# A change to a kernel

A Trainium2 kernel in raw Bass. Each change is traced through the code before it is run; then its result is given, and at the end why.

## The inputs

From the reference program:

~~~python
kernel_name = 'mk_flamingo_gated_d2_seqx_r8_65da0b'
~~~

The reference program's inputs, by name, type and shape:

~~~text
x: float32 [32, 64, 256]
ctx_2048: float32 [32, 64, 256]
mask_Bx2048x2048_ff0: float32 [32, 256, 256]
mask_BxS2_bk0: bool [32, 64]
g_xattn: float32 [2]
g_ffn: float32 [2]
L0_xattn_Wq: float32 [64, 64]
L0_xattn_bq: float32 [64]
L0_xattn_Wk: float32 [64, 64]
L0_xattn_bk: float32 [64]
L0_xattn_Wv: float32 [64, 64]
L0_xattn_bv: float32 [64]
L0_ffn_router_w: float32 [8, 256]
L0_ffn_gate_w: float32 [8, 512, 256]
L0_ffn_up_w: float32 [8, 512, 256]
L0_ffn_down_w: float32 [8, 256, 512]
L1_ffn_gate_up_proj: float32 [4, 256, 512]
L1_ffn_down_proj: float32 [4, 256, 256]
~~~

## The kernel

This version passes the check below. Parts that the changes do not touch are left out, as marked.

~~~python
from contextlib import ExitStack
import concourse.bass as bass
from concourse import mybir
F32 = mybir.dt.float32
BF16 = mybir.dt.bfloat16
F16 = mybir.dt.float16
U8 = mybir.dt.uint8
ALU = mybir.AluOpType
ACT = mybir.ActivationFunctionType
AX = mybir.AxisListType
B, S, D = 32, 64, 256
P = 128
NPAIR = B * S // P
H, DH = 8, 8
NE, NI = 8, 512
# ... lines 16 to 18 left out
KT = D // P
IB = NI // P
IB1 = NI1 // P
UNITS = 2 * NE
N_UNITS = ROUNDS * UNITS
FT = 4 * S
FIRST = 5
TAIL_STEP = B + 1
# ... lines 27 to 32 stand in the diff
G_UNSCALE = 1.0 / (W_SCALE * X_SCALE)
P_SCALE = 4096.0
HIGH = 3.0e38
class Steps:
    def __init__(self, eng, sem):
        self.eng, self.sem, self.n = eng, sem, 0
    def link(self, instruction):
        self.n += 1
        instruction.then_inc(self.sem, 1)
        self.eng.wait_ge(self.sem, self.n)
def build(nc, A, out):
    ctx = ExitStack()
    def sb(name, shape, dt):
        return ctx.enter_context(nc.sbuf_tensor(name, shape, dt))
    def sem(name):
        return ctx.enter_context(nc.semaphore(name))
    x_d = A["x"].rearrange("(p b) s d -> (b s) p d", b=2)
    ctx_d = A["ctx_2048"].rearrange("(p b) s d -> p (b s) d", b=2)
    mask_d = A["mask_Bx2048x2048_ff0"].rearrange("b (t n) m -> b n t m", t=2)
# ... lines 52 to 58 stand in the diff
        x_res = sb("x_res", [P, NPAIR, D], F32)
        stats = sb("stats", [P, 6], F32)
        mean_var = sb("mean_var", [P, NPAIR, 2], F32)
        rstd = sb("rstd", [P, NPAIR], F32)
        mv2 = sb("mv2", [P, 2], F32)
        ve2 = sb("ve2", [P, 1], F32)
        rstd2 = sb("rstd2", [P, 1], F32)
# ... lines 66 to 73 left out
        psY = ctx.enter_context(nc.psum_tensor("psY", [P, 2, 512], F32))
        ps1 = ctx.enter_context(nc.psum_tensor("ps1", [P, 2, 256], F32))
        psT = ctx.enter_context(nc.psum_tensor("psT", [P, 512], F32))
        psV = ctx.enter_context(nc.psum_tensor("psV", [P, 512], F32))
        psM = ctx.enter_context(nc.psum_tensor("psM", [P, 512], F32))
        bd = sb("bd", [P, P], F32)
        names = """x01_loaded ln01_in pow01_done stacks_set bias_set bias_turned biasT_ready x_loaded
            small_loaded stage0_loaded stage1_loaded stage2_loaded ctx0_loaded ctx1_loaded
# ... lines 82 to 88 stand in the diff
            sp_apart d0_loaded d1_loaded dw_split xt3_done ctxT_done sc_done sc_masked
            c_exp pT_ready pT_done read_done xn4T xn4_hi xn4_split cx0_loaded cx1_loaded d_gate
            d_tanh d_mul d_hi d_split d_down d_yevac d_yT d_out xn3_ready xn3T cxT
            mask_m_loaded bd_ready""".split()
        s = {n: sem(n) for n in names}
        w_gu = sb("w_gu", [P, 2, NE, 2, KT, NI], F16)
        w_dn = sb("w_dn", [P, 2, NE, IB, D], F16)
        w_rt = sb("w_rt", [P, KT, 2 * NE], F16)
        xT = sb("xT", [P, 2, 2, KT, FT], F16)
        wb = sb("wb", [P, 2, TILE], F32)
        early = ExitStack()
        def eb(name, shape, dt):
            return early.enter_context(nc.sbuf_tensor(name, shape, dt))
# ... lines 102 to 109 stand in the diff
        qk32 = eb("qk32", [P, 2, D], F32)
        rem = eb("rem", [P, 2, D], F32)
        parts = eb("parts", [P, 2, 3, D], BF16)
        v_parts = eb("v_parts", [P, 2, 2, 2 * H, VC], BF16)
        mask_in = eb("mask_in", [P, 2, 2, 256], F32)
        stage_t = eb("stage", [P, 3, 1024], F32)
        q_stack = eb("q_stack", [P, 2, 2, 2, 4, D], BF16)
# ... lines 117 to 124 stand in the diff
        lg = eb("lg", [P, NE], F32)
        lmax = eb("lmax", [P, 1], F32)
        pe_ = eb("probs", [P, NE], F32)
        lsum = eb("lsum", [P, 1], F32)
        gt = eb("gt", [P, NE, NE], F32)
# ... lines 130 to 135 stand in the diff
        early.close()
        late = ExitStack()
        def lb(name, shape, dt):
            return late.enter_context(nc.sbuf_tensor(name, shape, dt))
        d_gu = lb("d_gu", [P, 2, NE1, KT, 2 * NI1], F16)
        d_dn = lb("d_dn", [P, 2, NE1, IB1, D], F16)
        d_st = lb("d_st", [P, 2, 1536], F32)
        m_u8 = lb("m_u8", [P, NPAIR, P], U8)
        mm = lb("mm", [P, 2, P], F32)
# ... lines 145 to 171 left out
        STACK_DMAS = 2 * 6
        def weight_part(e, m, k, part):
            if m < 2:
# ... lines 175 to 187 stand in the diff
        steps = range(LATE_START + ROUNDS + 1)
        @block.sync
        def _(sp):
            sp.dma_start(x_res[:, 0:2, :], x_d[:, 0:2, :]).then_inc(s["x01_loaded"], 16)
            for w in range(3):
                sp.dma_start(stage_w[0:S, w, :].rearrange("o (b c) -> o b c", b=2),
                             w_in[w].unsqueeze(1).broadcast_to([S, 2, S])).then_inc(s["small_loaded"], 16)
# ... lines 195 to 207 left out
            def load_weight_stage(e, m):
                if e == NE:
                    return
                if e:
                    sp.wait_ge(s["wgrp_T"], 6 * (e - 1) + 2 * (m + 1))
                if m < 2:
                    src = A[("L0_ffn_gate_w", "L0_ffn_up_w")[m]][e].rearrange("(t p) h -> p t h", p=P)
                    dst = stage[m].rearrange("p (t h) -> p t h", t=IB)
                else:
                    src = A["L0_ffn_down_w"][e].rearrange("(t p) i -> p t i", p=P)
                    dst = stage[m].rearrange("p (t i) -> p t i", t=2)
                sp.dma_start(dst, src).then_inc(s[f"stage{m}_loaded"], 16)
            def load_mask(b, slot):
                sp.dma_start(mask_in[:, slot, :, :], mask_d[b]).then_inc(s[f"mask{slot}_loaded"], 16)
            def store_parts(par, q):
# ... lines 223 to 245 stand in the diff
                if e >= 2:
                    sp.wait_ge(s["dw_split"], 4 * (e - 1))
                sp.dma_start(d_st[:, e % 2, 0:1024].rearrange("p (t i) -> p t i", t=KT),
                             A["L1_ffn_gate_up_proj"][e].rearrange("(t p) i -> p t i", p=P)
                             ).then_inc(s[f"d{e % 2}_loaded"], 16)
                sp.dma_start(d_st[:, e % 2, 1024:1536].rearrange("p (t h) -> p t h", t=IB1),
                             A["L1_ffn_down_proj"][e].rearrange("(t p) h -> p t h", p=P)
                             ).then_inc(s[f"d{e % 2}_loaded"], 16)
            def load_late_ctx(j):
                if j >= 2:
                    sp.wait_ge(s["read_done"], j - 1)
                sp.dma_start(ctx2[:, j % 2, :, :], A["ctx_2048"].rearrange("(j u b) s d -> j (b s) u d", u=2, b=2)[j]
                             ).then_inc(s[f"cx{j % 2}_loaded"], 16)
            def open_late():
                sp.wait_ge(s["w_ready"], NPAIR)
                sp.wait_ge(s["parts_stored"], 16 * NPAIR)
                for slot in range(2):
                    sp.wait_ge(s[f"stack{slot}_loaded"], STACK_DMAS * 16 * (NPAIR // 2))
                    sp.wait_ge(s[f"ctx{slot}_loaded"], 16 * (NPAIR // 2))
                    sp.wait_ge(s[f"mask{slot}_loaded"], 16 * (B // 2))
# ... lines 266 to 291 stand in the diff
                    for e in range(3):
                        load_late_weights(e)
# ... lines 294 to 301 left out
            load_mask(0, 0)
            load_mask(1, 1)
            sp.dma_start(x_res[:, 2:16, :], x_d[:, 2:16, :]).then_inc(s["x_loaded"], 16)
# ... lines 305 to 311 stand in the diff
            for m in range(3):
                load_weight_stage(0, m)
# ... lines 314 to 317 left out
        def _(pool):
            st = Steps(pool, s["pool_step"])
            def cut_qk(q, first):
                remain = rem[:, :, :]
                if first:
                    pool.wait_ge(s["qk_copied"], 2 * q + 2)
                    pool.wait_ge(s["parts_stored"], 16 * q)
                    st.link(pool.tensor_copy(parts[:, :, 0, :], qk32[:, :, :]))
                    st.link(pool.tensor_tensor(remain, qk32[:, :, :], parts[:, :, 0, :], ALU.subtract))
                else:
                    st.link(pool.tensor_copy(parts[:, :, 1, :], remain))
                    pool.tensor_tensor(parts[:, :, 2, :], remain, parts[:, :, 1, :], ALU.subtract
                                       ).then_inc(s["qk_split"], 1)
            def cut_v(par, q):
# ... lines 332 to 334 left out
                dst = [v_parts[:, par, :, :, DH * c:DH * c + DH] for c in range(3)]
                st.link(pool.tensor_copy(dst[0], v))
                st.link(pool.tensor_tensor(remain, v, dst[0], ALU.subtract))
                st.link(pool.tensor_copy(dst[1], remain))
                pool.tensor_tensor(dst[2], remain, dst[1], ALU.subtract).then_inc(s["v_split"], 1)
            pool.sem_inc(s["w_split"], 2)
            pool.memset(ident[:, :], 0.0).then_inc(s["zeroed"], 1)
            pool.memset(minus_half[:, :], -0.5).then_inc(s["consts_ready"], 1)
            pool.memset(w_bd[:, :, :], 0.0).then_inc(s["consts_ready"], 1)
# ... lines 344 to 351 stand in the diff
            pool.memset(v_parts[:, :, :, :, :], 1.0).then_inc(s["stacks_set"], 1)
            for first in (True, False):
                cut_qk(0, first)
            pool.wait_ge(s["stacks_set"], 2)
            cut_v(0, 0)
            for first in (True, False):
# ... lines 358 to 368 stand in the diff
            def pow1():
                pool.wait_ge(s["ln_in"], 1)
# ... lines 371 to 374 left out
            def w_parts(e, m, k):
# ... lines 376 to 379 left out
                pool.tensor_tensor(weight_part(e, m, k, 1), wb[:, k, :], weight_part(e, m, k, 0), ALU.subtract
                                   ).then_inc(s["w_split"], 1)
            def h_low(u):
# ... lines 383 to 388 stand in the diff
            def late_low(j):
                pool.wait_ge(s["d_hi"], j + 1)
                pool.tensor_tensor(d_hp[:, 1, :], d_h, d_hp[:, 0, :], ALU.subtract).then_inc(s["d_split"], 1)
            def step(n):
                q, tail = n // 2, tail_pair(n)
# ... lines 394 to 399 stand in the diff
                        w_parts(n, hp, 0)
                    if ja is not None and hp == 0:
# ... lines 402 to 405 left out
                        late_pow(ja, 1)
                    if tail is not None and n % 2 == 0 and hp == 2:
# ... lines 408 to 419 stand in the diff
        def _(act):
            act.sem_inc(s["w_copied"], 2)
            act.wait_ge(s["small_loaded"], 16 * N_SMALL)
            act.activation(gates[:, :], gate_in[:, :], ACT.Tanh).then_inc(s["gates_ready"], 1)
            for w in range(2):
                act.activation(bias_turn[:, w, :].rearrange("p (i b h) -> p b h i", b=2, h=4),
# ... lines 426 to 432 stand in the diff
                    src = psM[rows, w * S:w * S + S]
                    if w < 2:
                        src = src.rearrange("p (h i) -> p h i", h=4)
                        dst = w_bd[rows, w, :].rearrange("p (i b h) -> p b h i", b=2, h=4)[:, b2]
                    else:
                        dst = w_bd[rows, w, S * b2:S * b2 + S]
                    act.activation(dst, src, ACT.Copy).then_inc(s["bias_ready"], 1)
            def w_copy(e, m, k):
# ... lines 441 to 443 left out
                act.activation(wb[:, k, :], (psG, psU)[k][:, :], ACT.Copy, scale=W_SCALE).then_inc(s["w_copied"], 1)
            def copy_qk(n):
                act.wait_ge(s["qk_projected"], n + 1)
                act.wait_ge(s["qk_split"], n)
                act.activation(qk32[:, 0, :], psM[:, 0:D], ACT.Identity, scale=DH ** -0.5,
                               bias=bias_qs[:, 0:1]).then_inc(s["qk_copied"], 1)
                act.activation(qk32[:, 1, :], psM[:, D:2 * D], ACT.Identity,
                               bias=bias_qk[:, 1:2]).then_inc(s["qk_copied"], 1)
# ... lines 452 to 467 stand in the diff
                act.wait_ge(s["xn2T_ready"], q + 1)
                if tile >= 2:
                    act.wait_ge(s["up_ready"], UNITS * (tile - 1))
                at = q % 2 * P
                act.activation(xT[:, tile % 2, 0, :, at:at + P], psM[:, 0:2 * P].rearrange("p (k t) -> p k t", k=KT),
                               ACT.Copy, scale=X_SCALE).then_inc(s["xt_hi"], 1)
# ... lines 474 to 477 left out
            def unit_tanh(u):
                act.wait_ge(s["gate_ready"], u + 1)
                act.activation(th, psG[:, :], ACT.Tanh, scale=0.5 * G_UNSCALE).then_inc(s["tanh_done"], 1)
# ... lines 481 to 496 left out
            def late_tanh(j):
                act.wait_ge(s["d_gate"], j + 1)
                act.activation(d_th, ps1[:, :, :].rearrange("p a b -> p (a b)"), ACT.Tanh,
                               scale=0.5 * G_UNSCALE).then_inc(s["d_tanh"], 1)
# ... lines 501 to 511 left out
            def step(n):
                q, tail = n // 2, tail_pair(n)
                ja, jb = late_at(n)
                for i in range(8):
                    g, hp, half = 8 * n + i, i // 2, i % 2
# ... lines 517 to 534 left out
                    else:
# ... lines 536 to 542 left out
                        if jb is not None and hp == 1:
# ... lines 544 to 554 stand in the diff
        @block.tensor
        def _(pe):
            def mm(out_, lhsT, rhs, start=True, stop=True, shares_bank=False):
                return pe.matmul(out_, lhsT, rhs, start=start, stop=stop, skip_group_check=shares_bank)
# ... lines 559 to 565 stand in the diff
            for w in range(2):
                pe.transpose(psV[:, w:w + 1], bias_turn[:, w, :], ident[0:1, 0:1]).then_inc(s["biasT_ready"], 1)
            for k in range(KT):
                last = pe.transpose(psY[:, 0, k * NE:k * NE + NE], rt_in[:, k * P:k * P + P], ident[0:NE, 0:NE])
            last.then_inc(s["router_T"], 1)
            def weight_transposes(e, m, k):
                pe.wait_ge(s[f"stage{m}_loaded"], 16 * e + 16)
# ... lines 573 to 577 left out
                for i in range(4):
                    if m < 2:
                        src = stage[m].rearrange("p (t h) -> p t h", t=IB)[:, i, k * P:k * P + P]
                    else:
                        src = stage[2].rearrange("p (t i) -> p t i", t=2)[
                            :, i % 2, (2 * k + i // 2) * P:(2 * k + i // 2) * P + P]
                    last = pe.transpose(bank[:, i * P:i * P + P], src, ident[:, :])
                last.then_inc(s["wgrp_T"], 1)
            def project_qk(par, q):
                pe.wait_ge(s["xn_ready"], q + 1)
                pe.wait_ge(s[f"ctx{par}_loaded"], 16 * (q // 2 + 1))
                mm(psM[:, 0:D], w_bd[:, 0, :], xn[:, :])
                mm(psM[:, D:2 * D], w_bd[:, 1, :], ctx_in[:, par, :]).then_inc(s["qk_projected"], 1)
            def project_v(par, q):
                for t in range(2):
                    last = mm(psM[:, t * P:t * P + P], ctx_in[:, par, t * P:t * P + P], w_bd[:, 2, :])
                last.then_inc(s["v_projected"], 1)
            def scores(g):
                n, i = g // H, g % H
# ... lines 597 to 629 stand in the diff
                pe.wait_ge(s["on_ready"], 2 * pair + 2)
                for nt in range(2):
                    last = pe.transpose(square(nt), on[:, nt, :], ident[:, :])
                last.then_inc(s["onT_ready"], 1)
            def turn_xn2(pair):
                pe.wait_ge(s["xn2_ready"], pair + 1)
                for k in range(KT):
                    last = pe.transpose(square(k), xn[:, k * P:k * P + P], ident[:, :])
                last.then_inc(s["xn2T_ready"], 1)
            def router(q):
                at, tp = slice(q % 2 * P, q % 2 * P + P), q // 2 % 2
# ... lines 641 to 643 left out
                for k in range(KT):
                    last = mm(psM[:, 0:NE], xT[:, tp, 1, k, at], w_rt[:, k, 0:NE], start=False, stop=(k == KT - 1))
                last.then_inc(s["router_done"], 1)
            def unit_in(u, bank, which, done):
                tile, e, ip = u // UNITS, u % UNITS // 2, u % 2
                for ib in range(2):
                    i0 = (2 * ip + ib) * P
                    j = 0
                    for kt in range(KT):
                        for wp, xp in ((0, 0), (1, 0), (0, 1)):
                            last = mm(bank[:, ib * FT:ib * FT + FT], w_gu[:, wp, e, which, kt, i0:i0 + P],
# ... lines 655 to 731 left out
            def late_place(ja, jb, hp, place):
                at = (hp, place)
                if ja is not None:
# ... lines 735 to 750 left out
                    elif at == (3, 0):
                        pe.wait_ge(s["pT_done"], ja + 1)
                        for u in range(2):
                            last = mm(psV[:, u * D:u * D + D], pT[:, u, :], ctx2[:, ja % 2, u, :])
# ... lines 755 to 759 left out
                if jb is not None:
# ... lines 761 to 773 left out
                    elif at == (3, 1):
                        pe.wait_ge(s["d_yevac"], jb + 1)
                        for u in range(2):
                            for hb in range(2):
                                at2 = (u * 2 + hb) * P
                                last = pe.transpose(psT[:, at2:at2 + P], d_yT[:, hb, u * P:u * P + P], ident[:, :])
                        last.then_inc(s["d_yT"], 1)
            def step(n):
                q, tail = n // 2, tail_pair(n)
                ja, jb = late_at(n)
                copies = 6 * min(n, NE)
                for i in range(8):
# ... lines 786 to 798 stand in the diff
                            unit_gate(u0, copies)
                        else:
# ... lines 801 to 821 stand in the diff
                            pe.wait_ge(s["v_copied"], q + 2)
                        project_qk(q % 2, q + 2)
                    if half == 0:
# ... lines 825 to 831 left out
        def _(dve):
# ... lines 833 to 846 left out
            def norm1(q):
# ... lines 848 to 852 left out
                dve.tensor_scalar(xn[:, :], x_res[:, q, :], mean_var[:, q, 0:1], rstd[:, q:q + 1],
                                  ALU.subtract, ALU.mult).then_inc(s["xn_ready"], 1)
            def bias_to_v(q):
                dve.wait_ge(s["v_projected"], q + 1)
                dve.wait_ge(s["qk_split"], q + 1)
                dve.wait_ge(s["v_split"], q)
                vps = psM[:, 0:2 * P].rearrange("p (t c) -> p t c", t=2)
                dve.tensor_tensor(rem[:, :, P:2 * P], vps, bias_v[:, :].unsqueeze(1).broadcast_to([P, 2, P]),
                                  ALU.add).then_inc(s["v_copied"], 1)
            def maxima(g):
                n, i = g // H, g % H
                if i == 0:
                    dve.wait_ge(s[f"mask{n % 2}_loaded"], 16 * (n // 2 + 1))
# ... lines 866 to 880 stand in the diff
                dve.wait_ge(s["pv_done"], 8 * n + 8)
                pv = psV[:, 0:2 * H * VC].rearrange("p (g c) -> p g c", c=VC)
                dve.tensor_reduce(o_sum[:, :, :, :].rearrange("p t h d -> p (t h) d"),
                                  pv[:, :, 0:3 * DH].rearrange("p g (c d) -> p g d c", c=3), AX.X, ALU.add)
                dve.reciprocal(o_rec[:, :, :].rearrange("p t h -> p (t h)"), pv[:, :, 3 * DH]
                               ).then_inc(s["pv_evac"], 1)
                dve.wait_ge(s["pv_evac"], n + 1)
                st.link(dve.tensor_scalar(o_rec[:, :, :], o_rec[:, :, :], gates[:, 0:1], None, ALU.mult))
                dve.tensor_tensor(on[:, :, 64 * b2:64 * b2 + 64].rearrange("p t (h d) -> p t h d", d=DH),
                                  o_sum[:, :, :, :], o_rec[:, :, :].unsqueeze(3).broadcast_to([P, 2, H, DH]),
                                  ALU.mult).then_inc(s["on_ready"], 1)
# ... lines 892 to 904 left out
            def x_low(q):
                dve.wait_ge(s["xt_hi"], q + 1)
                at, tp = q % 2 * P, q // 2 % 2
# ... lines 908 to 948 left out
            def add_expert(eg, t):
                tile, e = eg // NE, eg % NE
                row = 2 * tile + t
                dve.wait_ge(s["down_done"], 4 * eg + 4)
                dve.wait_ge(s["w_ready"], 2 * tile + 2)
                if e:
                    dve.wait_ge(s["y_used"], 2 * eg - 1 + t)
                dve.scalar_tensor_tensor(out=x_res[:, row, :], in0=psY[:, eg % 2, t * D:t * D + D],
                                         scalar=tokw[:, row * NE + e:row * NE + e + 1], in1=x_res[:, row, :],
                                         op0=ALU.mult, op1=ALU.add).then_inc(s["y_used"], 1)
            norm1(0)
            dve.wait_ge(s["small_loaded"], 16 * N_SMALL)
            bias_to_v(0)
# ... lines 962 to 968 stand in the diff
                st.link(dve.scalar_tensor_tensor(out=w_rt[:, k, NE:2 * NE], in0=psY[:, 0, k * NE:k * NE + NE],
                                                 scalar=W_SCALE, in1=w_rt[:, k, 0:NE], op0=ALU.mult,
                                                 op1=ALU.subtract))
            def late_cut(e):
                dve.wait_ge(s[f"d{e % 2}_loaded"], 32 * (e // 2 + 1))
                g_in = d_st[:, e % 2, 0:1024].rearrange("p (t i) -> p t i", t=KT)
                d_in = d_st[:, e % 2, 1024:1536].rearrange("p (t i) -> p t i", t=IB1)
                for src, dst in ((g_in, d_gu), (d_in, d_dn)):
                    st.link(dve.tensor_scalar(dst[:, 0, e, :, :], src, W_SCALE, None, ALU.mult))
                    dve.scalar_tensor_tensor(out=dst[:, 1, e, :, :], in0=src, scalar=W_SCALE, in1=dst[:, 0, e, :, :],
                                             op0=ALU.mult, op1=ALU.subtract).then_inc(s["dw_split"], 2)
# ... lines 980 to 1017 left out
            def late_x_low(j):
                dve.wait_ge(s["xn4_hi"], 2 * j + 2)
                for u in range(2):
                    for k in range(KT):
                        at = (u * KT + k) * P
# ... lines 1023 to 1026 left out
            def late_mul(j):
# ... lines 1028 to 1032 left out
                dve.scalar_tensor_tensor(out=d_h, in0=psT[:, :], scalar=0.5 * G_UNSCALE * G_UNSCALE,
                                         in1=d_ga, op0=ALU.mult, op1=ALU.mult).then_inc(s["d_mul"], 1)
            def late_out(j):
# ... lines 1036 to 1038 left out
                dve.tensor_tensor(xo[:, :, :], psT[:, :].rearrange("p (u h) -> p u h", u=2), x_res[:, 2 * j:2 * j + 2, :],
                                  ALU.add).then_inc(s["d_out"], 1)
            def step(n):
                q, tail = n // 2, tail_pair(n)
                ja, jb = late_at(n)
                for i in range(8):
                    g, hp, half = 8 * n + i, i // 2, i % 2
# ... lines 1046 to 1052 stand in the diff
                        if e == 0:
                            dve.wait_ge(s["mask_m_loaded"], 16)
                            st.link(dve.tensor_scalar(dy_gate[:, :], gates[:, 3:4], 1.0 / W_SCALE, None, ALU.mult))
# ... lines 1056 to 1059 left out
                            late_masks(ja)
                        if jb is not None and hp == 1:
# ... lines 1062 to 1069 stand in the diff
                            up_mul(u1)
                    else:
# ... lines 1072 to 1098 stand in the diff
                            late_norm(ja, 0)
                        if ja is not None and hp == 3:
# ... lines 1101 to 1127 left out
~~~

## The check

Each version is built for the chip and then run in the instruction-level simulator with its race detector on. The run must end, and the outputs must be finite and agree with the reference within bounds. A version can fail by a data race, a semaphore race, a deadlock, NaN or inf, wrong values, a read of memory that it has not written, or a refusal by the build. The simulator fills memory that was never written with NaN and refuses most reads of bytes that still belong to an earlier tile.

## Change 1, to the kernel above

~~~diff
--- before.py
+++ after.py
@@ -27,6 +27,7 @@
 VC = 3 * DH + 1
 EPS = 1e-5
 LATE_START = 4 * ROUNDS + 3
+LOW_ON_POOL = 8 * B
 CUT_STEP = {TAIL_STEP: {3: 0}, TAIL_STEP + 1: {0: 1, 1: 2, 2: 3}}
 W_SCALE = 64.0
 X_SCALE = 256.0
@@ -52,7 +53,6 @@
     part_d = nc.dram_tensor("part_scratch", (2, 2, 3, P, D), BF16, kind="Internal").ap()
     with ctx:
         ident = sb("ident", [P, P], F32)
-        ident_b = sb("ident_b", [P, P], BF16)
         minus_half = sb("minus_half", [P, NPAIR], F32)
         gates = sb("gates", [P, 4], F32)
         gate_in = sb("gate_in", [P, 4], F32)
@@ -82,7 +82,7 @@
             mask0_loaded mask1_loaded parts_stored stack0_loaded out_stored consts_ready zeroed gates_ready
             v_copied x1_done lg_done y_used x3_done d_upT wst_T router_T wgrp_T w_copied
             w_split bias_ready ln_in pow_done xn_ready qk_projected v_projected qk_copied w_hi
-            qk_split v_split scores_done max_done exp_done p_turned stack1_loaded phi_done plo_done pv_done
+            qk_split v_split scores_done max_done exp_done p_turned0 p_turned1 p_turned2 stack1_loaded phi_done plo_done plo_pool pv_done
             pv_evac on_ready onT_ready xn2_ready xn2T_ready xt_hi xt_split router_done
             logits_done route_exp w_ready gate_ready up_ready tanh_done
             gate_used up_used h_hi h_split down_done dve_step pool_step
@@ -102,8 +102,6 @@
         w_bd = eb("w_bd", [P, 3, P], F32)
         bias_qk = eb("bias_qk", [P, 2], F32)
         bias_qs = eb("bias_qs", [P, 1], F32)
-        bias_row = eb("bias_row", [1, 2, S], F32)
-        bias_turn = eb("bias_turn", [1, 2, P], F32)
         bias_v = eb("bias_v", [P, P], F32)
         tri = eb("tri", [P, NE, NE], F32)
         ctx_in = eb("ctx_in", [P, 2, D], F32)
@@ -117,8 +115,8 @@
         k_stack = eb("k_stack", [P, 2, 2, 4, D], BF16)
         low_max = eb("low_max", [P, 2 * H], F32)
         p32 = eb("p32", [P, 2, 2, 256], F32)
-        p_hi = eb("p_hi", [P, 2, 2, 256], F16)
-        p_lo = eb("p_lo", [P, 2, 2, 256], F16)
+        p_parts = eb("p_parts", [P, 3, 2, 2, 256], F16)
+        p_turn = eb("p_turn", [P, 3, 2, 2, 2, P], F16)
         o_sum = eb("o_sum", [P, 2, H, DH], F32)
         o_rec = eb("o_rec", [P, 2, H], F32)
         on = eb("on", [P, 2, P], F32)
@@ -130,6 +128,9 @@
         ge = eb("ge", [P, NE, NE], F32)
         excl = eb("excl", [P, NE], F32)
         keep = eb("keep", [P, NE], F32)
+        p_flat = p32[0:1, :, :, :].rearrange("p a b n -> p (a b n)")
+        bias_row = p_flat[:, 3 * P:4 * P].rearrange("p (w n) -> p w n", w=2)
+        bias_turn = p_flat[:, 4 * P:6 * P].rearrange("p (w n) -> p w n", w=2)
         stage_w = p32[:, :, :, :].rearrange("p a b n -> p (a b n)")[:, 0:3 * P].rearrange("p (w c) -> p w c", w=3)
         stage = [stage_t[:, m, :] for m in range(3)]
         rt_in = on[0:NE, :, :].rearrange("p t c -> p (t c)")
@@ -175,13 +176,21 @@
                 return w_gu[:, part, e, m, k, :]
             return w_dn[:, part, e, 2 * k:2 * k + 2, :].rearrange("p t h -> p (t h)")
         def unit_at(n, hp, lag):
-            u = 4 * (n - FIRST) + hp - lag
+            u = 4 * (n - FIRST) + hp - 1 - lag
             return u if 0 <= u < N_UNITS else None
         def expert_after(u):
             return u // 2 if u is not None and u % 2 else None
         def tail_pair(n):
             q = n // 2 - 1 if n % 2 == 0 else (n - 3) // 2
             return q if 0 <= q < NPAIR else None
+        def score_bank(g):
+            return (ps1[:, :, :], psT[:, :].rearrange("p (t m) -> p t m", t=2))[g % 2]
+        def turned(g):
+            return s[f"p_turned{g % 3}"], 16 * (g // 3 + 1)
+        def low_done(g):
+            if g < LOW_ON_POOL:
+                return s["plo_done"], g + 1
+            return s["plo_pool"], g - LOW_ON_POOL + 1
         def late_at(n):
             j = n - LATE_START
             return (j if 0 <= j < ROUNDS else None), (j - 1 if 0 < j <= ROUNDS else None)
@@ -223,23 +232,24 @@
                 sp.wait_ge(s["qk_split"], q + 1)
                 sp.dma_start(part_d[par].rearrange("w c r n -> r w c n"),
                              parts[:, :, :, :]).then_inc(s["parts_stored"], 16)
-            def load_stacks(par, q):
+            def load_stacks(par, q, piece):
                 sp.wait_ge(s["parts_stored"], 16 * (q + 1))
-                for hh in range(2):
-                    lo, hi = 64 * hh, 64 * hh + 64
-                    src = [[part_d[par, w, c].rearrange("(g d r) n -> g d (r n)", g=2, d=DH)[hh]
-                            for c in range(3)] for w in range(2)]
-                    for i in range(2):
-                        sp.dma_start(
-                            q_stack[lo + 24 * i:lo + 24 * i + 24, par, hh, :, :, :].rearrange("r b h n -> r (b h n)"),
-                            src[0][i].unsqueeze(1).broadcast_to([DH, 3, 2048])
-                        ).then_inc(s[f"stack{par}_loaded"], 16)
-                        sp.dma_start(
-                            k_stack[lo + 24 * i:lo + 24 * i + 24, par, :, :, :].rearrange("r b h n -> r (b h n)"),
-                            part_d[par, 1].rearrange("c (g d r) n -> g d c (r n)", g=2, d=DH)[hh]
-                        ).then_inc(s[f"stack{par}_loaded"], 16)
+                hh, i = piece // 2, piece % 2
+                lo = 64 * hh
+                src = [[part_d[par, w, c].rearrange("(g d r) n -> g d (r n)", g=2, d=DH)[hh]
+                        for c in range(3)] for w in range(2)]
+                sp.dma_start(
+                    q_stack[lo + 24 * i:lo + 24 * i + 24, par, hh, :, :, :].rearrange("r b h n -> r (b h n)"),
+                    src[0][i].unsqueeze(1).broadcast_to([DH, 3, 2048])
+                ).then_inc(s[f"stack{par}_loaded"], 16)
+                sp.dma_start(
+                    k_stack[lo + 24 * i:lo + 24 * i + 24, par, :, :, :].rearrange("r b h n -> r (b h n)"),
+                    part_d[par, 1].rearrange("c (g d r) n -> g d c (r n)", g=2, d=DH)[hh]
+                ).then_inc(s[f"stack{par}_loaded"], 16)
+                if i == 0:
                     sp.dma_start(q_stack[lo + 48:lo + 56, par, hh, :, :, :].rearrange("r b h n -> r (b h n)"),
                                  src[0][2]).then_inc(s[f"stack{par}_loaded"], 16)
+                else:
                     sp.dma_start(k_stack[lo + 48:lo + 56, par, :, :, :].rearrange("r b h n -> r (b h n)"),
                                  src[1][0]).then_inc(s[f"stack{par}_loaded"], 16)
             def load_late_weights(e):
@@ -266,26 +276,38 @@
                 sp.dma_start(m_u8[:, :, :],
                              A["mask_BxS2_bk0"].rearrange("(q p b) s -> q p (b s)", q=1, b=2).broadcast_to([P, NPAIR, P])
                              ).then_inc(s["mask_m_loaded"], 16)
+            def turn(g):
+                sem, count = low_done(g)
+                sp.wait_ge(s["phi_done"], g + 1)
+                sp.wait_ge(sem, count)
+                if g >= 3:
+                    sp.wait_ge(s["pv_done"], g - 2)
+                sem, count = turned(g)
+                sp.dma_start(p_turn[:, g % 3, :, :, :, :].rearrange("p a t m n -> p (a t m) n"),
+                             p_parts[:, g % 3, :, :, :].rearrange("p a t m -> p (a t m)"), transpose=True
+                             ).then_inc(sem, 16)
             def step(n):
                 q, par = n // 2, n // 2 % 2
                 ja, jb = late_at(n)
-                if n % 2 == 0 and q + 1 < NPAIR:
-                    sp.wait_ge(s["scores_done"], 8 * n)
-                    load_stacks(1 - par, q + 1)
-                    if q + 3 < NPAIR:
+                even = n % 2 == 0
+                for i in range(8):
+                    g = 8 * n + i
+                    if 1 <= g <= 8 * B:
+                        turn(g - 1)
+                    if i == 0 and 1 <= n and n + 1 < B:
+                        sp.wait_ge(s["max_done"], 16 * n)
+                        load_mask(n + 1, (n + 1) % 2)
+                    if even and i == 1 and 1 <= q and q + 1 < NPAIR:
+                        sp.wait_ge(s[f"stack{1 - par}_loaded"], STACK_DMAS * 16 * ((q + 1) // 2))
+                        store_parts(1 - par, q + 1)
+                    if even and i == 2 and q + 3 < NPAIR:
                         sp.wait_ge(s["v_projected"], q + 2)
                         sp.dma_start(ctx_in[:, 1 - par, :], ctx_d[q + 3]).then_inc(s[f"ctx{1 - par}_loaded"], 16)
-                if n < NE:
-                    load_weight_stage(n + 1, 0)
-                    load_weight_stage(n + 1, 1)
-                if n % 2 == 1 and q + 2 < NPAIR:
-                    sp.wait_ge(s[f"stack{par}_loaded"], STACK_DMAS * 16 * (q // 2 + 1))
-                    store_parts(par, q + 2)
-                if n + 2 < B:
-                    sp.wait_ge(s["max_done"], 16 * (n + 1))
-                    load_mask(n + 2, n % 2)
-                if n < NE:
-                    load_weight_stage(n + 1, 2)
+                    if even and 3 <= i < 7 and q + 1 < NPAIR:
+                        sp.wait_ge(s["scores_done"], 8 * n)
+                        load_stacks(1 - par, q + 1, i - 3)
+                    if n < NE and i in (2, 4, 6):
+                        load_weight_stage(n + 1, i // 2 - 1)
                 if n == TAIL_STEP:
                     open_late()
                     load_late_ctx(0)
@@ -305,7 +327,8 @@
             store_parts(0, 0)
             sp.wait_ge(s["stacks_set"], 2)
             sp.wait_ge(s["dve_step"], 1)
-            load_stacks(0, 0)
+            for piece in range(4):
+                load_stacks(0, 0, piece)
             store_parts(1, 1)
             sp.wait_ge(s["v_projected"], 1)
             sp.dma_start(ctx_in[:, 0, :], ctx_d[2]).then_inc(s["ctx0_loaded"], 16)
@@ -344,8 +367,6 @@
             pool.wait_ge(s["zeroed"], 1)
             pool.affine_select(out=ident[:, :], in_=ident[:, :], compare_op=ALU.not_equal, fill=1.0,
                                base=0, pattern=[[-1, P]], channel_multiplier=1).then_inc(s["consts_ready"], 1)
-            pool.wait_ge(s["consts_ready"], 3)
-            pool.tensor_copy(ident_b[:, :], ident[:, :]).then_inc(s["consts_ready"], 1)
             pool.wait_ge(s["ln01_in"], 1)
             pool.tensor_tensor(rstd[:, 0:2], rstd[:, 0:2], minus_half[:, 0:2], ALU.pow).then_inc(s["pow01_done"], 1)
             pool.memset(k_stack[:, :, :, :, :], 1.0).then_inc(s["stacks_set"], 1)
@@ -358,11 +379,11 @@
                 cut_qk(1, first)
             pool.memset(tri[:, :, :], 1.0).then_inc(s["consts_ready"], 1)
             pool.memset(bd[:, :], 0.0).then_inc(s["bd_ready"], 1)
-            pool.wait_ge(s["consts_ready"], 5)
+            pool.wait_ge(s["consts_ready"], 4)
             pool.affine_select(out=tri[:, :, :], in_=tri[:, :, :], compare_op=ALU.is_gt, fill=0.0,
                                base=0, pattern=[[1, NE], [-1, NE]], channel_multiplier=0).then_inc(s["consts_ready"], 1)
             pool.wait_ge(s["bd_ready"], 1)
-            pool.wait_ge(s["consts_ready"], 6)
+            pool.wait_ge(s["consts_ready"], 5)
             for q in range(2):
                 pool.memset(bd[64 * q:64 * q + 64, 64 * q:64 * q + 64], 1.0).then_inc(s["bd_ready"], 1)
             pool.wait_ge(s["bd_ready"], 3)
@@ -383,6 +404,13 @@
                 pool.wait_ge(s["h_hi"], u + 1)
                 pool.tensor_tensor(hp_lo[:, u % 2, :], hb32[:, u % 2, :], hp_hi[:, u % 2, :], ALU.subtract
                                    ).then_inc(s["h_split"], 1)
+            def p_low(g):
+                pool.wait_ge(s["phi_done"], g + 1)
+                if g >= 3:
+                    pool.wait_ge(*turned(g - 3))
+                pool.scalar_tensor_tensor(out=p_parts[:, g % 3, 1, :, :], in0=p32[:, g % 2, :, :], scalar=P_SCALE,
+                                          in1=p_parts[:, g % 3, 0, :, :], op0=ALU.mult, op1=ALU.subtract
+                                          ).then_inc(s["plo_pool"], 1)
             def late_pow(j, i):
                 pool.wait_ge(s["ln_in"], 1 + NPAIR + 2 * j + i + 1)
                 pool.tensor_tensor(crs[:, :], cve[:, :], minus_half[:, 0:2], ALU.pow).then_inc(s["pow_done"], 1)
@@ -394,6 +422,8 @@
                 ja, jb = late_at(n)
                 for hp in range(4):
                     u1 = unit_at(n, hp, 1)
+                    if LOW_ON_POOL <= 8 * n + 2 * hp - 1 < 8 * B:
+                        p_low(8 * n + 2 * hp - 1)
                     if (n, hp) == (0, 3):
                         pow1()
                     if n < NE and hp < 3:
@@ -408,12 +438,16 @@
                         pow2(tail)
                     if n < NE and hp < 3:
                         w_parts(n, hp, 1)
+                    if LOW_ON_POOL <= 8 * n + 2 * hp < 8 * B:
+                        p_low(8 * n + 2 * hp)
                     if u1 is not None:
                         h_low(u1)
                     if (n % 2, hp) == (0, 1) and q + 1 < NPAIR:
                         cut_v((q + 1) % 2, q + 1)
-                    if n % 2 == 1 and hp >= 2 and q + 2 < NPAIR:
-                        cut_qk(q + 2, hp == 2)
+                    if n % 2 == 1 and hp == 3 and q + 2 < NPAIR:
+                        cut_qk(q + 2, True)
+                    if n % 2 == 0 and n and hp == 0 and q + 1 < NPAIR:
+                        cut_qk(q + 1, False)
             for n in steps:
                 step(n)
         @block.scalar
@@ -426,7 +460,7 @@
                                bias_row[:, w, :].rearrange("p (b h i) -> p b h i", b=1, h=4).broadcast_to([1, 2, 4, 16]),
                                ACT.Copy).then_inc(s["bias_turned"], 1)
             act.wait_ge(s["wst_T"], 3)
-            act.wait_ge(s["consts_ready"], 4)
+            act.wait_ge(s["consts_ready"], 3)
             for w in range(3):
                 for b2 in range(2):
                     rows = slice(S * b2, S * b2 + S)
@@ -452,16 +486,16 @@
             def exps(g):
                 act.wait_ge(s["max_done"], 2 * g + 2)
                 if g >= 2:
-                    act.wait_ge(s["p_turned"], g - 1)
+                    act.wait_ge(*low_done(g - 2))
                 for nt in range(2):
                     col = 2 * (g % H) + nt
-                    act.activation(p32[:, g % 2, nt, :], ps1[:, nt, :], ACT.Exp, bias=low_max[:, col:col + 1], scale=-1.0
+                    act.activation(p32[:, g % 2, nt, :], score_bank(g)[:, nt, :], ACT.Exp, bias=low_max[:, col:col + 1], scale=-1.0
                                    ).then_inc(s["exp_done"], 1)
             def p_high(g):
-                act.wait_ge(s["p_turned"], g + 1)
-                if g >= 2:
-                    act.wait_ge(s["pv_done"], g - 1)
-                act.activation(p_hi[:, g % 2, :, :], psT[:, :].rearrange("p (m n) -> p m n", m=2), ACT.Copy, scale=P_SCALE
+                act.wait_ge(s["exp_done"], 2 * g + 2)
+                if g >= 3:
+                    act.wait_ge(*turned(g - 3))
+                act.activation(p_parts[:, g % 3, 0, :, :], p32[:, g % 2, :, :], ACT.Copy, scale=P_SCALE
                                ).then_inc(s["phi_done"], 1)
             def x_high(q):
                 tile = q // 2
@@ -544,11 +578,11 @@
                             late_copy("d_mul", jb, d_hp[:, 0, :], d_h, "d_hi")
                         if ja is not None and hp == 2:
                             late_copy("pT_ready", ja, pT[:, :, :].rearrange("p u t -> p (u t)"), psV[:, 0:2 * P], "pT_done")
-                    if tail is not None and (n % 2, i) == (0, 5):
+                    if tail is not None and (n % 2, i) == (0, 7):
                         x_high(tail)
-                    if tail is not None and (n % 2, i) == (1, 0):
+                    if tail is not None and (n % 2, i) == (1, 2):
                         route_exp(tail)
-                    if (n % 2, i) == (1, 3) and q + 2 < NPAIR:
+                    if (n % 2, i) == (1, 5) and q + 2 < NPAIR:
                         copy_qk(q + 2)
             for n in steps:
                 step(n)
@@ -559,7 +593,7 @@
             def square(sl):
                 return psM[:, sl * P:sl * P + P]
             pe.wait_ge(s["small_loaded"], 16 * N_SMALL)
-            pe.wait_ge(s["consts_ready"], 4)
+            pe.wait_ge(s["consts_ready"], 3)
             for w in range(3):
                 pe.transpose(psM[:, w * S:w * S + S], stage_w[0:S, w, :], ident[0:S, 0:S]).then_inc(s["wst_T"], 1)
             pe.wait_ge(s["bias_turned"], 2)
@@ -597,33 +631,24 @@
                 par, b2, hp, hh = n // 2 % 2, n % 2, i // 2, i % 2
                 if (n % 2, i) == (0, 0):
                     pe.wait_ge(s[f"stack{par}_loaded"], STACK_DMAS * 16 * (n // 4 + 1))
-                if g:
-                    pe.wait_ge(s["exp_done"], 2 * g)
+                if g >= 2:
+                    pe.wait_ge(s["exp_done"], 2 * (g - 1))
                 for nt in range(2):
-                    last = mm(ps1[:, nt, :], q_stack[:, par, hh, b2, hp, nt * P:nt * P + P],
+                    last = mm(score_bank(g)[:, nt, :], q_stack[:, par, hh, b2, hp, nt * P:nt * P + P],
                               k_stack[:, par, b2, hp, :])
                 last.then_inc(s["scores_done"], 1)
-            def turn_p(g):
-                pe.wait_ge(s["exp_done"], 2 * g + 2)
-                if g:
-                    pe.wait_ge(s["plo_done"], g)
-                for mt in range(2):
-                    for nt in range(2):
-                        at = mt * 256 + nt * P
-                        last = pe.transpose(psT[:, at:at + P], p32[:, g % 2, nt, mt * P:mt * P + P], ident[:, :])
-                last.then_inc(s["p_turned"], 1)
             def times_v(g):
                 n, h = g // H, g % H
                 par, b2 = n // 2 % 2, n % 2
-                pe.wait_ge(s["plo_done"], g + 1)
+                pe.wait_ge(*turned(g))
                 if h == 0:
                     pe.wait_ge(s["v_split"], n // 2 + 1)
                     if n:
                         pe.wait_ge(s["pv_evac"], n)
                 for nt in range(2):
                     dst = psV[:, (nt * H + h) * VC:(nt * H + h + 1) * VC]
-                    for i, (part, mt) in enumerate(((p_hi, 0), (p_hi, 1), (p_lo, 0), (p_lo, 1))):
-                        last = mm(dst, part[:, g % 2, mt, nt * P:nt * P + P], v_parts[:, par, mt, b2 * H + h, :],
+                    for i, (part, mt) in enumerate(((0, 0), (0, 1), (1, 0), (1, 1))):
+                        last = mm(dst, p_turn[:, g % 3, part, nt, mt, :], v_parts[:, par, mt, b2 * H + h, :],
                                   start=(i == 0), stop=(i == 3))
                 last.then_inc(s["pv_done"], 1)
             def turn_attention(pair):
@@ -786,13 +811,9 @@
                     g, hp, half = 8 * n + i, i // 2, i % 2
                     if g < 8 * B:
                         scores(g)
-                    if 1 <= g <= 8 * B:
-                        turn_p(g - 1)
                     if n < NE and hp < 3:
                         weight_transposes(n, hp, half)
                         copies += 1
-                    if 2 <= g <= 8 * B + 1:
-                        times_v(g - 2)
                     u0, u2 = unit_at(n, hp, 0), unit_at(n, hp, 2)
                     if u0 is not None:
                         if half == 0:
@@ -801,21 +822,23 @@
                             unit_up(u0, copies)
                     if u2 is not None:
                         unit_down(u2, half)
+                    if 3 <= g <= 8 * B + 2:
+                        times_v(g - 3)
                     if (n % 2, i) == (0, 0) and q + 1 < NPAIR:
                         pe.wait_ge(s["qk_copied"], 2 * (q + 2))
                         project_v((q + 1) % 2, q + 1)
-                    if tail is not None and (n % 2, i) == (0, 2):
+                    if tail is not None and (n % 2, i) == (0, 4):
                         if tail:
                             pe.wait_ge(s["lg_done"], tail)
                         if q + 1 < NPAIR:
                             pe.wait_ge(s["v_copied"], q + 2)
                         turn_attention(tail)
-                    if tail is not None and (n % 2, i) == (0, 5):
+                    if tail is not None and (n % 2, i) == (0, 7):
                         pe.wait_ge(s["x1_done"], tail + 1)
                         turn_xn2(tail)
-                    if tail is not None and (n % 2, i) == (0, 7):
+                    if tail is not None and (n % 2, i) == (1, 1):
                         router(tail)
-                    if (n % 2, i) == (1, 2) and q + 2 < NPAIR:
+                    if (n % 2, i) == (1, 4) and q + 2 < NPAIR:
                         if tail is not None:
                             pe.wait_ge(s["lg_done"], tail + 1)
                         else:
@@ -866,15 +889,15 @@
                 dve.wait_ge(s["scores_done"], g + 1)
                 for nt in range(2):
                     col = 2 * i + nt
-                    dve.tensor_tensor_reduce(out=ps1[:, nt, :], in0=ps1[:, nt, :], in1=mask_in[:, n % 2, nt, :],
+                    dve.tensor_tensor_reduce(out=score_bank(g)[:, nt, :], in0=score_bank(g)[:, nt, :], in1=mask_in[:, n % 2, nt, :],
                                              scale=-1.0, scalar=HIGH, op0=ALU.add, op1=ALU.min,
                                              accum_out=low_max[:, col:col + 1]).then_inc(s["max_done"], 1)
             def p_low(g):
                 dve.wait_ge(s["phi_done"], g + 1)
-                if g >= 2:
-                    dve.wait_ge(s["pv_done"], g - 1)
-                dve.scalar_tensor_tensor(out=p_lo[:, g % 2, :, :], in0=psT[:, :].rearrange("p (m n) -> p m n", m=2),
-                                         scalar=P_SCALE, in1=p_hi[:, g % 2, :, :], op0=ALU.mult, op1=ALU.subtract
+                if g >= 3:
+                    dve.wait_ge(*turned(g - 3))
+                dve.scalar_tensor_tensor(out=p_parts[:, g % 3, 1, :, :], in0=p32[:, g % 2, :, :],
+                                         scalar=P_SCALE, in1=p_parts[:, g % 3, 0, :, :], op0=ALU.mult, op1=ALU.subtract
                                          ).then_inc(s["plo_done"], 1)
             def pv_out(n):
                 b2 = n % 2
@@ -962,7 +985,7 @@
             norm1(1)
             dve.wait_ge(s["x_loaded"], 16)
             norm1_stats(2, 4)
-            dve.wait_ge(s["consts_ready"], 6)
+            dve.wait_ge(s["consts_ready"], 5)
             dve.wait_ge(s["router_T"], 1)
             for k in range(KT):
                 st.link(dve.tensor_scalar(w_rt[:, k, 0:NE], psY[:, 0, k * NE:k * NE + NE], W_SCALE, None, ALU.mult))
@@ -1046,7 +1069,7 @@
                     done = expert_after(unit_at(n, hp, 3))
                     if g < 8 * B:
                         maxima(g)
-                    if 1 <= g <= 8 * B:
+                    if 1 <= g <= min(8 * B, LOW_ON_POOL):
                         p_low(g - 1)
                     if half == 0:
                         e = CUT_STEP.get(n, {}).get(hp)
@@ -1062,8 +1085,6 @@
                             late_mul(jb)
                         if ja is not None and hp == 2:
                             late_masked(ja)
-                    if done is not None:
-                        add_expert(done, half)
                     if half == 0:
                         u1 = unit_at(n, hp, 1)
                         if u1 is not None:
@@ -1072,27 +1093,29 @@
                         u0 = unit_at(n, hp, 0)
                         if u0 is not None:
                             gate_mul(u0)
+                    if i == 3 and 1 <= n <= B:
+                        pv_out(n - 1)
+                    if done is not None:
+                        add_expert(done, half)
                     if n == 0 and i < 6:
                         norm1_stats(4 + 2 * i, 6 + 2 * i)
                     if (n, i) == (0, 6):
                         norm1_var(2, NPAIR, s["ln_in"])
-                    if i == 1 and 1 <= n <= B:
-                        pv_out(n - 1)
                     if (n % 2, i) == (0, 2) and q + 1 < NPAIR:
                         bias_to_v(q + 1)
-                    if tail is not None and (n % 2, i) == (0, 3):
+                    if tail is not None and (n % 2, i) == (0, 5):
                         attention_to_x(tail)
-                    if tail is not None and (n % 2, i) == (0, 4):
+                    if tail is not None and (n % 2, i) == (0, 6):
                         norm2(tail)
-                    if tail is not None and (n % 2, i) == (0, 6):
+                    if tail is not None and (n % 2, i) == (1, 0):
                         x_low(tail)
-                    if (n % 2, i) == (0, 7) and q + 2 < NPAIR:
+                    if (n % 2, i) == (1, 1) and q + 2 < NPAIR:
                         norm1(q + 2)
-                    if tail is not None and (n % 2, i) == (1, 0):
+                    if tail is not None and (n % 2, i) == (1, 2):
                         logits(tail)
-                    if tail is not None and (n % 2, i) == (1, 2):
+                    if tail is not None and (n % 2, i) == (1, 4):
                         route_compare(tail)
-                    if tail is not None and (n % 2, i) == (1, 3):
+                    if tail is not None and (n % 2, i) == (1, 5):
                         route_keep(tail)
                     if half == 1:
                         if ja is not None and hp == 0:
~~~

### Trace

1. Hunks in order.
- Constants: `LOW_ON_POOL = 8 * B` = 256. `ident_b` is removed.
- Semaphores: `p_turned` becomes `p_turned0..2`, and `plo_pool` is new.
- Early SBUF: `bias_row`/`bias_turn` become views of `p32`. `p_hi`/`p_lo` become `p_parts` (3 slots), and `p_turn` is added.
- Helpers: `unit_at` is delayed by one hp. `score_bank` alternates `ps1`/`psT`; `turned` and `low_done` are new.
- SP: `load_stacks` is cut into four pieces, `turn` is a transposing DMA, and the step is reordered.
- Pool: `consts_ready` counts drop by one, `p_low` is added, `cut_qk` is split over two steps.
- ACT: `exps`, `p_high` and some slots. PE: `turn_p` is removed, `scores`/`times_v` change, slots move. DVE: `maxima`, `p_low`, slots.

2. Layout of the turn. The source `p_parts[:, g % 3]` flattened is [128, 2·2·256 = 1024] F16. The destination is [128, 8, 128]. Block j = (a, t, mt) holds columns 128j..128j+127, so partition p of block (a, t, mt) is column mt·128+p of row tile t. `times_v` reads `p_turn[:, g % 3, part, nt, mt, :]` with (part, mt) order (0,0),(0,1),(1,0),(1,1): hi then lo, as before. The dtype has 2 bytes, the destination is SBUF, and 128 is a multiple of 16, which meets the constraints the Trainium skill lists for a DMA transpose; it is issued on SP, so HWDGE. All transposes printed come from SP, one stream, so the two-stream corruption does not arise.

3. Is each slot ordered? g=0: `p_high(0)` waits `exp_done` 2, `p_low(0)` waits `phi_done` 1, and `turn(0)` waits `phi_done` 1 and `plo_done` 1, then raises `p_turned0` to 16. g=3: ACT and DVE wait `p_turned0` ≥ 16 before rewriting slot 0, and `turn(3)` waits `pv_done` ≥ 1, so `times_v(0)` has read `p_turn` slot 0. g=255: slot 0, count 16·86 = 1376, with the prior turn 252 required first. Could two turns share one semaphore in flight? `turn(g)` needs `pv_done` g-2, hence `times_v(g-3)`, which waited for the full count of `turn(g-3)`. Every wait on the old count also precedes the new increment. The Trainium skill says only the full 16 means landed; each wait takes a full multiple.

4. `p32`, two slots. `exps(g)` rewrites slot g%2 after `low_done(g - 2)`, i.e. `plo_done` ≥ g-1. That op follows `phi_done` g-1, so both readers of g-2 are past. Since g < 256 always, the `plo_pool` branch and Pool's `p_low` are never taken, and a semaphore never raised is never waited on.

5. PSUM score banks. `scores(g)` waits `exp_done` ≥ 2(g-1), the exps of g-2 in the same bank. `ps1` and `psT` are each 2 KiB. Removing `turn_p` takes `psT`'s older early use away. Does the late phase meet it? From `FT` = 256 tokens there are 8 rounds over 16 pairs, making `LATE_START` 35 (the definition of `ROUNDS` is left out). The scores end at step 31, their exps by about 32, and the late phase starts at 35.

6. Views in `p32`: `stage_w` has floats 0–383, `bias_row` 384–511 (2×64), `bias_turn` 512–767 (2×128), disjoint. First overwrite: `exps(0)`, behind `max_done`, behind `scores(0)`. PE transposes `bias_turn` earlier, and the skill has matmuls complete in program order. ACT reads `bias_row` itself, and PE waits `bias_turned` 2 for that result. The view shapes equal the old tensors'.

7. `consts_ready`: minus_half, w_bd, ident make 3; tri memset 4; tri select 5. Waits are 3 (ACT, PE), 4 and 5 (Pool), 5 (DVE). All can be met.

8. Stacks: piece i=0 issues q, k, q; i=1 issues q, k, k. That is 3 × 4 = 12 = `STACK_DMAS`. Step 0 loads pair 1 after `parts_stored` 32 from the prologue. Step 2 stores pair 2 at i=1, waiting for 12·16·1 on `stack0_loaded`, the pair 0 load; then it loads after `scores_done` 16, pairs below 1 finished. Masks: step 1 loads mask 2 after `max_done` 16, step 30 loads mask 31 after 480. None is missed.

9. Does the split `cut_qk` let something into `rem`? Pair q+1: first half at the odd step's hp 3, second at the next even step's hp 0. `bias_to_v(q + 1)` writes `rem` only after `qk_split` q+2, and `cut_v` follows at hp 1. `parts` part 0 waits `parts_stored`, and the store waits the final `qk_split`. SP blocks at i=1 on this Pool work, but `turn(8n)` is already issued and PE at i=1 needs only `turned(8n-2)`.

10. Tail slots. `times_v(8n-1)` is issued at i=2; `pv_out(n-1)` at i=3; `turn_attention` i=4; `attention_to_x` 5; `norm2` 6; `turn_xn2` and `x_high` 7; then odd `x_low` 0, `router` 1, `logits`/`route_exp` 2, `project_qk` 4, `route_compare` 4, `copy_qk` and `route_keep` 5. Pool's `pow2` sits at hp 2 and blocks on DVE's `attention_to_x` at i=5, holding `h_low` of hp 2. PE needs that split at `unit_down` of i=6. Is it a cycle? `attention_to_x` needs `scores(8n+5)`, which PE issues before that `unit_down`, and the `add_expert` before it needs only older downs. No cycle.

11. Units: tile t now starts at step 4t+5, hp 1. `x_low` of pair 2t+1 is at i=0 of that step and PE's gate at i=2. Expert 0's add falls at step 4t+6 hp 1, after `route_keep` at i=5. The last unit, 127, is at step 37 hp 0, its add at hp 3, inside the 44 steps. The waits of `weight_transposes` on PSUM reuse are left out; they cannot be counted against the shift.

12. Late overlay: `open_late` waits `w_ready` 16, raised at step 33, i=5. `late_cut(0)` is at step 33, i=6, behind it on DVE. The last `p_turn` reads precede `pv_done`, hence `w_ready`; no cycle and no early reuse.

13. Operands: `p_low` reads two SBUF tensors on DVE, both starting at partition 0, and writes F16 to SBUF. Space: the old pair was 4096 B, the new 12288 B; freed are 256 + 512 + 1024 B, net about +6400 B. A rough sum of printed tensors lies near the limit, but several are left out, so the exact total cannot be formed.

14. Weighing. No printed wait is missing. The riskiest access is the transposing DMA into `p_turn`, closed by `sp.wait_ge(s["pv_done"], g - 2)` and PE's `pe.wait_ge(*turned(g))`. Remaining doubts are the SBUF total and the unseen bank waits for weights. A pass is the forecast.

Verdict before the run: it passes the check (chance of passing: 77 in 100).

### Result

The version failed with a data race.

~~~text
RaceCondition: Single-core race (core 0)
READ(minus_half) without proper synchronization with prior op WRITE(minus_half) which is Pool instruction #6, but this READ is only synchronized with Pool instructions through #5.
Prior Instruction I-1639 :  PL Memset out=[dt.float32@minus_half_set:[[16, 128], [1, 16]]] mode=Const constant=3204448256  update:S[consts_ready]++1
Current Instruction I-1646 :  PL TensorTensor wait:S[ln01_in]>=1 out=[dt.float32@rstd_set:[[16, 128], [1, 2]]] in=[dt.float32@rstd_set:[[16, 128], [1, 2]], dt.float32@minus_half_set:[[16, 128], [1, 2]]] op=AluOpType.pow  update:S[pow01_done]++1
~~~

## Trying a fix

I-1639, Pool instruction #6, is the memset of `minus_half`, raising `consts_ready`. I-1646 is the `pow` on `rstd[:, 0:2]`, which reads it; Pool is synchronized with itself only through #5, the `ident` memset covered by `zeroed` 1. `ln01_in` says nothing of `minus_half`. With `ident_b`, the change also deleted `pool.wait_ge(s["consts_ready"], 3)`, which had covered this read. Step 7 only checked that the remaining counts can be met. The repair can put a wait before the `pow`. Count 3 covers the `minus_half`, `w_bd` and `ident` increments whatever their order. A wait at `pow1` would be too late. Later counts 4 and 5 remain right, since a wait raises nothing.

~~~diff
--- before.py
+++ after.py
@@ -368,4 +368,5 @@
             pool.affine_select(out=ident[:, :], in_=ident[:, :], compare_op=ALU.not_equal, fill=1.0,
                                base=0, pattern=[[-1, P]], channel_multiplier=1).then_inc(s["consts_ready"], 1)
+            pool.wait_ge(s["consts_ready"], 3)
             pool.wait_ge(s["ln01_in"], 1)
             pool.tensor_tensor(rstd[:, 0:2], rstd[:, 0:2], minus_half[:, 0:2], ALU.pow).then_inc(s["pow01_done"], 1)
~~~

The three awaited increments belong to Pool instructions issued earlier, and `affine_select` needs only `zeroed` 1, so the wait can be met and closes the read. It adds no bytes and no increment. The build has reached the simulator, which answers the SBUF total. What remains is a second fault that this early race hid: the transposing turn, the moved tail slots, or a left-out bank wait in `weight_transposes` against the shifted `unit_at`. A pass is likelier than not. Chance of passing: 77 in 100.

The patched version passed the check.

The pass confirms that the restored wait closes the reported race and that no second fault was hidden behind it in this check; the patched version was not run on a chip. It cures the fault with a true ordering and keeps the whole change. The first `pow` now also waits for the `w_bd` memset and the `ident` select, which it does not read. No other printed place shows the slip. The run does not test the count 3 against a smaller one.

## Why change 1 failed

The rule comes from the message: program order on Pool does not count as an ordering, and a wait or an explicit drain must order the read after the write. Before the change, the deleted wait for 3 did this, though it stood there for the `ident_b` copy: it came before the first `pow` on the same queue.

On a chip, the Trainium skill's GPSIMD page names the danger as a core reading partitions that a different core wrote. Both operands here start at partition 0, so each core reads what it wrote itself, with a memset and a select in between. By that page only the checker objects; a chip is not run.

The trace in hindsight. Step 7 is true in its counts but incomplete: "Waits are 3 (ACT, PE), 4 and 5 (Pool), 5 (DVE). All can be met." It checked that the renumbered counts are reachable, and never asked what the deleted Pool wait for 3 had ordered. Step 1 had already lost it, reporting only that Pool's counts "drop by one". Step 14's "No printed wait is missing" is therefore false.

Step 1 records that `ident_b` is removed, but no step mentions the wait deleted beside its copy, although the context lines of the same hunk show the next Pool compute instruction reading `minus_half[:, 0:2]`. Later `pow` instructions were safe, since Pool's wait for 4 precedes them.

The recounted figures of steps 3, 8, 11 and 13 hold: 16·86 = 1376, 12 stack DMAs, 44 steps and +6400 B. The patched version passed, so step 14's doubts about the SBUF total and the bank waits for weights did not come true in this check.

To carry over. When a change deletes a wait along with the instruction it stood before, list at least every read and write that it ordered before it, and every later instruction behind it that touches the same bytes or, on another engine, the same PSUM bank and quadrant. For each pair in which at least one writes, or in which two engines touch one PSUM bank and quadrant, find another wait or an explicit drain that orders it; two matmuls, which complete in program order, need none in this kernel. For this checker that includes a Pool memset read by a later Pool instruction.
